# A change to a kernel

A Trainium2 kernel in Tile. Each change is traced through the code before it is run; then its result is given, and at the end why.

## The inputs

From the reference program:

~~~python
kernel_name = 'mk_perceiver_d1_seqx_r2_46bd22'
~~~

The reference program's inputs, by name, type and shape:

~~~text
x: float32 [16, 64, 2048]
ctx_4096: float32 [16, 1601, 2048]
L0_xattn_conv_w: float32 [1, 2, 7]
L0_xattn_bn_gamma: float32 [1]
L0_xattn_bn_beta: float32 [1]
L0_attn_wq: float32 [2048, 2048]
L0_attn_wk: float32 [2048, 512]
L0_attn_wv: float32 [2048, 512]
L0_attn_wo: float32 [2048, 2048]
L0_ffn_gate_w: float32 [8, 2048]
L0_ffn_base_w: float32 [2048, 2048]
L0_ffn_base_b: float32 [2048]
L0_ffn_lora_A: float32 [8, 16, 2048]
L0_ffn_lora_B: float32 [8, 2048, 16]
~~~

## The kernel

This version passes the check below. Lines that stand in the diff are not repeated here, as marked.

~~~python
from contextlib import ExitStack
import numpy as np
import concourse.bass as bass
import concourse.tile as tile
# ... lines 5 to 10 stand in the diff
P = 128
B, S, D = 16, 64, 2048
T = B * S
NC = D // P
# ... lines 15 to 22 stand in the diff
PAD = -3.0e38
C_ID, C_COS, C_SIN, C_MASK, C_SHIFT = 0, 128, 192, 256, 320
N_SHIFT = 390
N_CONST = C_SHIFT + N_SHIFT
def constants():
    c = np.zeros((P, N_CONST), np.float32)
    c[:, C_ID:C_ID + P] = np.eye(P, dtype=np.float32)
    freqs = np.float32(1.0) / np.float32(10000.0) ** (
# ... lines 31 to 44 stand in the diff
    nc = tc.nc
# ... lines 46 to 88 stand in the diff
        nc.scalar.dma_start(out=gsb, in_=gamma.partition_broadcast(P))
        bsb = gp.tile([P, 1], F32, name="bsb")
        nc.scalar.dma_start(out=bsb, in_=beta.partition_broadcast(P))
# ... lines 92 to 98 stand in the diff
                else:
                    nc.vector.scalar_tensor_tensor(
                        band[:, ch, :], shift, w, band[:, ch, :], ALU.mult, ALU.add)
# ... lines 102 to 110 stand in the diff
                    nc.sync.dma_start(out=c[:, :CTX], in_=cT[b, k * P:(k + 1) * P, :])
                    nc.gpsimd.memset(c[:, CTX:], BIG)
                    m8 = tp.tile([P, 4, 8], F32, tag="m8", name=f"m8_{b}_{k}")
                    for r in range(4):
                        nc.vector.max(out=m8[:, r, :], in_=c)
                        nc.vector.match_replace(
                            out=c, in_to_replace=m8[:, r, :], in_values=c, imm_value=GONE)
                    last = tp.tile([P, 72], F32, tag="last", name=f"last_{b}_{k}")
                    nc.scalar.copy(last[:, :S], c[:, :S])
# ... lines 120 to 131 stand in the diff
            v = pooled[:, 1, side, :, :]
            nc.vector.tensor_scalar(v, v, 1.0 / S, S / n, ALU.mult, ALU.mult)
        pz = bank("pz")
        pz4 = pz.rearrange("p (s k b) -> p s k b", s=2, k=NC)
        for ch in range(2):
            nc.tensor.matmul(pz4, band[:, ch, P:2 * P], pooled[:, ch, :, :, :],
                             start=(ch == 0), stop=False)
        for ch in range(2):
            nc.tensor.matmul(pz4[:, :, :NC - 1, :], band[:, ch, :P], pooled[:, ch, :, 1:, :],
# ... lines 141 to 147 stand in the diff
        stat = gp.tile([P, 2, 2], F32, name="stat")
        for what in range(2):
            if what == 0:
                nc.vector.tensor_reduce(part, g2, AX.X, ALU.add)
            else:
                sq = gp.tile([P, 2, NC * B], F32, name="sq")
                for side in range(2):
                    nc.vector.tensor_scalar(
                        g2[:, side, :], g2[:, side, :], stat[:, 0, side:side + 1], None,
                        ALU.subtract)
                nc.vector.tensor_tensor(sq, g2, g2, ALU.mult)
                nc.vector.tensor_reduce(part, sq, AX.X, ALU.add)
            pst = bank(f"pst_{what}")
            nc.tensor.matmul(pst[:, :2], mean_w, part, start=True, stop=True)
            nc.vector.tensor_scalar(stat[:, what, :], pst[:, :2], 1.0 / 16, None, ALU.mult)
        rs = gp.tile([P, 2], F32, name="rs")
        nc.scalar.activation(rs, stat[:, 1, :], AF.Sqrt, bias=eps)
        nc.vector.reciprocal(rs, rs)
        for side in range(2):
            g = g2[:, side, :]
# ... lines 168 to 371 stand in the diff
    import concourse.bacc as bacc
    from concourse.bass_utils import run_bass_kernel_spmd
    a = np.asarray
    ins = {
        "xT": a(x).reshape(T, D).T,
        "cT": a(ctx_4096).transpose(0, 2, 1),
        "cst": constants(),
# ... lines 379 to 388 stand in the diff
        "la": blocks(a(L0_ffn_lora_A).reshape(E * R, D).T)[0],
        "lb": a(L0_ffn_lora_B).transpose(0, 2, 1).reshape(E * R, D),
    }
    nc = bacc.Bacc("TRN2", target_bir_lowering=False, num_devices=1)
    arrays, args = {}, []
    for name, v in ins.items():
        arrays[f"in_{name}_dram"] = v = np.ascontiguousarray(v)
        args.append(nc.dram_tensor(f"in_{name}_dram", v.shape, mybir.dt.from_np(v.dtype),
                                   kind="ExternalInput").ap())
    args.append(nc.dram_tensor("out_0_dram", (D, T), F32, kind="ExternalOutput").ap())
    with tile.TileContext(nc) as tc:
        block_kernel(tc, *args)
    r = run_bass_kernel_spmd(nc, [arrays], core_ids=[0])
    return np.ascontiguousarray(r.results[0]["out_0_dram"].T).reshape(B, S, D)
~~~

## The check

Each version is built for the chip and then run in the instruction-level simulator with its race detector on. The run must end, and the outputs must be finite and agree with the reference within bounds. A version can fail by a data race, a semaphore race, a deadlock, NaN or inf, wrong values, a read of memory that it has not written, or a refusal by the build. The simulator fills memory that was never written with NaN and refuses most reads of bytes that still belong to an earlier tile. Tile gives a tile its slot at its first write; tiles of one tag take their slots in the order in which the code first writes them, while other ready work may be reordered; a deadlock over slots is found when the kernel is built.

## Change 1, to the kernel above

~~~diff
--- before.py
+++ after.py
@@ -5,6 +5,8 @@
 from concourse import mybir
 from concourse._compat import with_exitstack
 F32 = mybir.dt.float32
+F32R = mybir.dt.float32r
+U8 = mybir.dt.uint8
 AF = mybir.ActivationFunctionType
 ALU = mybir.AluOpType
 AX = mybir.AxisListType
@@ -15,8 +17,12 @@
 CTX = 1601
 K_TOP = 38
 HD, NH, NKV = 64, 32, 8
+REPS = NH // NKV
+KP = NKV // 2
 E, R = 8, 16
 HALF = T // 2
+HB = B // 2
+CK = 4
 EPS = 1e-5
 BIG = float(np.finfo(np.float32).max)
 GONE = float(np.finfo(np.float32).min)
@@ -31,14 +37,13 @@
         np.arange(0, HD, 2, dtype=np.float32) / np.float32(HD))
     ang = np.outer(np.arange(S, dtype=np.float32), freqs.astype(np.float32)).astype(np.float32)
     c[:, C_COS:C_COS + S] = np.tile(np.cos(ang).T, (4, 1))
-    c[:, C_SIN:C_SIN + S] = np.tile(np.sin(ang).T, (4, 1))
+    sin = np.sin(ang).T
+    c[:, C_SIN:C_SIN + S] = np.concatenate([-sin, sin, -sin, sin])
     q = np.arange(P)[:, None] % S
     c[:, C_MASK:C_MASK + S] = np.where(np.arange(S)[None, :] > q, np.float32(-1e30), np.float32(0))
     p = np.arange(P)
     c[p, C_SHIFT + p + 131] = 1.0
     return c
-def halves():
-    return [(h, slice(h * HALF, (h + 1) * HALF)) for h in range(2)]
 @with_exitstack
 def block_kernel(ctx: ExitStack, tc: tile.TileContext, xT, cT, cst, cw, gamma, beta,
                  wq, wk, wv, wo, gw, bw, bb, la, lb, outT):
@@ -46,43 +51,31 @@
     PSUM = bass.MemoryType.PSUM
     const = ctx.enter_context(tc.tile_pool(name="const", bufs=1))
     big = ctx.enter_context(tc.tile_pool(name="big", bufs=1))
-    ps = ctx.enter_context(tc.tile_pool(name="ps", bufs=8, space=PSUM))
+    kvp = ctx.enter_context(tc.tile_pool(name="kvp", bufs=1))
+    psj = ctx.enter_context(tc.tile_pool(name="psj", bufs=4, space=PSUM))
+    psa = ctx.enter_context(tc.tile_pool(name="psa", bufs=4, space=PSUM))
     dram = ctx.enter_context(tc.tile_pool(name="dram", bufs=1, space=bass.MemoryType.DRAM))
     def bank(name):
-        return ps.tile([P, 512], F32, tag="ps", name=name)
+        return psa.tile([P, 512], F32, tag="psa", name=name)
+    def jbank(name):
+        return psj.tile([P, 512], F32, tag="psj", name=name)
     mean_w = const.tile([P, P], F32, name="mean_w")
     nc.vector.memset(mean_w, 1.0 / D)
     eps = const.tile([P, 1], F32, name="eps")
     nc.vector.memset(eps, EPS)
-    x1_d = dram.tile([NC, P, T], F32, name="x1_d")
-    def layernorm(pool, dst, src, nm):
-        mean = pool.tile([P, T], F32, tag="ln_mean", name=f"mean_{nm}")
-        rstd = pool.tile([P, T], F32, tag="ln_rstd", name=f"rstd_{nm}")
-        pm = [bank(f"pm_{nm}_{h}") for h, _ in halves()]
-        for k in range(NC):
-            for h, cols in halves():
-                nc.tensor.matmul(pm[h], mean_w, src[:, k, cols], start=(k == 0), stop=(k == NC - 1))
-        for h, cols in halves():
-            nc.scalar.copy(mean[:, cols], pm[h])
-        pv = [bank(f"pv_{nm}_{h}") for h, _ in halves()]
-        for k in range(NC):
-            eng = nc.gpsimd if k % 2 else nc.vector
-            eng.tensor_tensor(dst[:, k, :], src[:, k, :], mean, ALU.subtract)
-            sq = pool.tile([P, T], F32, tag="ln_sq", name=f"sq_{nm}_{k}", bufs=2)
-            nc.scalar.activation(sq, dst[:, k, :], AF.Square)
-            for h, cols in halves():
-                nc.tensor.matmul(pv[h], mean_w, sq[:, cols], start=(k == 0), stop=(k == NC - 1))
-        for h, cols in halves():
-            nc.scalar.activation(rstd[:, cols], pv[h], AF.Sqrt, bias=eps)
-            nc.vector.reciprocal(rstd[:, cols], rstd[:, cols])
-        for k in range(NC):
-            eng = nc.gpsimd if k % 2 else nc.vector
-            eng.tensor_tensor(dst[:, k, :], dst[:, k, :], rstd, ALU.mult)
-    X = big.tile([P, NC, T], F32, tag="A", name="X")
-    F = big.tile([P, NC, T], F32, tag="B", name="F")
+    csb = const.tile([P, C_SHIFT], F32, name="csb")
+    nc.scalar.dma_start(out=csb, in_=cst[:, :C_SHIFT])
+    ident = csb[:, C_ID:C_ID + P]
+    mean0 = const.tile([P, T], F32, name="mean0")
+    std0 = const.tile([P, T], F32, name="std0")
+    rstds = const.tile([P, 2, HALF], F32, name="rstds")
+    gate = const.tile([P, 2, NC, B], F32, name="gate")
+    y_d = [dram.tile([NC, P, HALF], F32, name=f"y_d{h}") for h in range(2)]
+    X = [big.tile([P, NC, HALF], F32, tag=f"half{h}", name=f"X{h}") for h in range(2)]
+    M = kvp.tile([P, 2, NC, HALF], U8, tag="kv", name="M")
     with tc.tile_pool(name="gate", bufs=1) as gp:
-        csb = gp.tile([P, N_CONST], F32, name="csb")
-        nc.scalar.dma_start(out=csb, in_=cst)
+        band_c = gp.tile([P, N_SHIFT], F32, name="band_c")
+        nc.scalar.dma_start(out=band_c, in_=cst[:, C_SHIFT:])
         wsb = gp.tile([P, 14], F32, name="wsb")
         nc.scalar.dma_start(out=wsb, in_=cw.partition_broadcast(P))
         gsb = gp.tile([P, 1], F32, name="gsb")
@@ -92,7 +85,7 @@
         band = gp.tile([P, 2, 3 * P], F32, name="band")
         for ch in range(2):
             for t in range(7):
-                shift = csb[:, C_SHIFT + t:C_SHIFT + t + 3 * P]
+                shift = band_c[:, t:t + 3 * P]
                 w = wsb[:, ch * 7 + t:ch * 7 + t + 1]
                 if t == 0:
                     nc.vector.tensor_scalar(band[:, ch, :], shift, w, None, ALU.mult)
@@ -102,9 +95,30 @@
         pooled = gp.tile([P, 2, 2, NC, B], F32, name="pooled")
         with tc.tile_pool(name="ln1", bufs=1) as lnp, tc.tile_pool(name="top", bufs=2) as tp:
             for k in range(NC):
-                nc.scalar.dma_start(out=X[:, k, :], in_=xT[k * P:(k + 1) * P, :])
-            layernorm(lnp, X, X, "x")
+                for h in range(2):
+                    nc.scalar.dma_start(out=X[h][:, k, :],
+                                        in_=xT[k * P:(k + 1) * P, h * HALF:(h + 1) * HALF])
+            for h in range(2):
+                cols = slice(h * HALF, (h + 1) * HALF)
+                pm = bank(f"pm0_{h}")
+                for k in range(NC):
+                    nc.tensor.matmul(pm, mean_w, X[h][:, k, :], start=(k == 0), stop=(k == NC - 1))
+                nc.scalar.copy(mean0[:, cols], pm)
+                pv = bank(f"pv0_{h}")
+                for k in range(NC):
+                    nc.vector.tensor_tensor(X[h][:, k, :], X[h][:, k, :], mean0[:, cols],
+                                            ALU.subtract)
+                    sq = lnp.tile([P, HALF], F32, tag="sq", name=f"sq0_{h}_{k}", bufs=2)
+                    nc.scalar.activation(sq, X[h][:, k, :], AF.Square)
+                    nc.tensor.matmul(pv, mean_w, sq, start=(k == 0), stop=(k == NC - 1))
+                nc.scalar.activation(std0[:, cols], pv, AF.Sqrt, bias=eps)
+                rstd = lnp.tile([P, HALF], F32, tag="rstd0", name=f"rstd0_{h}")
+                nc.vector.reciprocal(rstd, std0[:, cols])
+                for k in range(NC):
+                    nc.vector.tensor_tensor(X[h][:, k, :], X[h][:, k, :], rstd, ALU.mult)
             for b in range(B):
+                h, b8 = divmod(b, HB)
+                cols = slice(b8 * S, (b8 + 1) * S)
                 sel = tp.tile([P, NC, 72], F32, tag="sel", name=f"sel_{b}")
                 for k in range(NC):
                     c = tp.tile([P, CTX + 2], F32, tag="c", name=f"c_{b}_{k}", bufs=4)
@@ -120,12 +134,14 @@
                     nc.vector.max(out=last[:, S:], in_=c)
                     nc.vector.match_replace(
                         out=sel[:, k, :], in_to_replace=last[:, S:], in_values=last, imm_value=GONE)
-                cols = slice(b * S, (b + 1) * S)
+                Xb = X[h][:, :, cols]
+                nc.vector.tensor_scalar(M[:, h, :, cols], sel[:, :, :S], GONE, None, ALU.is_equal)
+                f = tp.tile([P, NC, S], F32, tag="f", name=f"f_{b}", bufs=1)
                 nc.vector.scalar_tensor_tensor(
-                    F[:, :, cols], sel[:, :, :S], GONE, X[:, :, cols], ALU.is_equal, ALU.mult)
+                    f, sel[:, :, :S], GONE, Xb, ALU.is_equal, ALU.mult)
                 rest = tp.tile([P, NC, S], F32, tag="rest", name=f"rest_{b}", bufs=1)
-                nc.gpsimd.tensor_tensor(rest, X[:, :, cols], F[:, :, cols], ALU.subtract)
-                for side, src in ((0, F[:, :, cols]), (1, rest)):
+                nc.gpsimd.tensor_tensor(rest, Xb, f, ALU.subtract)
+                for side, src in ((0, f), (1, rest)):
                     nc.vector.tensor_reduce(pooled[:, 0, side, :, b], src, AX.X, ALU.max)
                     nc.vector.tensor_reduce(pooled[:, 1, side, :, b], src, AX.X, ALU.add)
         for side, n in ((0, K_TOP), (1, S - K_TOP)):
@@ -141,7 +157,6 @@
                              start=False, stop=False)
             nc.tensor.matmul(pz4[:, :, 1:, :], band[:, ch, 2 * P:], pooled[:, ch, :, :NC - 1, :],
                              start=False, stop=(ch == 1))
-        gate = gp.tile([P, 2, NC, B], F32, name="gate")
         g2 = gate.rearrange("p s k b -> p s (k b)")
         nc.vector.tensor_copy(g2, pz.rearrange("p (s n) -> p s n", s=2))
         part = gp.tile([P, 2], F32, name="part")
@@ -168,204 +183,337 @@
             nc.vector.tensor_scalar(g, g, rs[:, side:side + 1], gsb, ALU.mult, ALU.mult)
             nc.vector.tensor_scalar(g, g, bsb, 0.0, ALU.add, ALU.max)
         nc.scalar.activation(g2, g2, AF.Sigmoid)
-        with tc.tile_pool(name="apply", bufs=2) as ap:
+    nc.vector.tensor_tensor(gate[:, 0], gate[:, 0], gate[:, 1], ALU.subtract)
+    spool = ctx.enter_context(tc.tile_pool(name="spool", bufs=1))
+    wp = ctx.enter_context(tc.tile_pool(name="wp", bufs=3))
+    tp = ctx.enter_context(tc.tile_pool(name="tp", bufs=2))
+    def split(hi, lo, src):
+        nc.scalar.copy(hi, src)
+        nc.vector.tensor_tensor(lo, src, hi.bitcast(F32), ALU.subtract)
+    def weights(src, nm):
+        raw = wp.tile([P, 512], F32, tag="raw", name=f"w_{nm}", bufs=4)
+        nc.sync.dma_start(out=raw, in_=src)
+        hi = wp.tile([P, 512], F32R, tag="hi", name=f"wh_{nm}")
+        lo = wp.tile([P, 512], F32R, tag="lo", name=f"wl_{nm}")
+        split(hi, lo, raw)
+        return hi, lo
+    def product(out, w, x, start, stop):
+        nc.tensor.matmul(out, w[0], x[0], start=start, stop=False)
+        nc.tensor.matmul(out, w[0], x[1], start=False, stop=False)
+        nc.tensor.matmul(out, w[1], x[0], start=False, stop=stop)
+    def operand(h, nm):
+        return tuple(spool.tile([P, NC, HALF], F32R, tag=f"s{i}", name=f"s{i}_{nm}{h}")
+                     for i in range(2))
+    def project(wsrc, xs, nm, last=True):
+        out = jbank(f"pp_{nm}")
+        for c in range(NC // CK):
+            hi, lo = weights(wsrc[:, c * 512:(c + 1) * 512], f"{nm}_{c}")
+            for i in range(CK):
+                k = c * CK + i
+                cols = slice(i * P, (i + 1) * P)
+                product(out, (hi[:, cols], lo[:, cols]), (xs[0][:, k, :], xs[1][:, k, :]),
+                        k == 0, last and k == NC - 1)
+        return out
+    def mixed(h):
+        cols = slice(h * HALF, (h + 1) * HALF)
+        if h == 0:
+            pm, pv = bank(f"pm1_{h}"), bank(f"pv1_{h}")
+        acc = [tp.tile([P, HALF], F32, tag=f"acc{i}", name=f"acc{i}_{h}", bufs=1) for i in range(2)] if h else None
+        for k in range(NC):
+            u = tp.tile([P, HALF], F32, tag="ta", name=f"u_{h}_{k}")
+            for b in range(HB):
+                bc = slice(b * S, (b + 1) * S)
+                g1, g0 = (gate[:, s, k, h * HB + b:h * HB + b + 1] for s in range(2))
+                if b < 4:
+                    nc.scalar.activation(u[:, bc], M[:, h, k, bc], AF.Identity, bias=g0, scale=g1)
+                else:
+                    nc.vector.tensor_scalar(u[:, bc], M[:, h, k, bc], g1, g0, ALU.mult, ALU.add)
+            nc.vector.tensor_tensor(u, u, std0[:, cols], ALU.add)
+            x = X[h][:, k, :]
+            nc.vector.tensor_tensor(x, x, u, ALU.mult)
+            sq = tp.tile([P, HALF], F32, tag="tb", name=f"sq1_{h}_{k}")
+            nc.scalar.activation(sq, x, AF.Square)
+            if h == 0:
+                nc.tensor.matmul(pm, mean_w, x, start=(k == 0), stop=(k == NC - 1))
+                nc.tensor.matmul(pv, mean_w, sq, start=(k == 0), stop=(k == NC - 1))
+            elif k == 0:
+                nc.gpsimd.tensor_copy(acc[0], x)
+                nc.gpsimd.tensor_copy(acc[1], sq)
+            else:
+                nc.gpsimd.tensor_tensor(acc[0], acc[0], x, ALU.add)
+                nc.vector.tensor_tensor(acc[1], acc[1], sq, ALU.add)
+        return (pm, pv) if h == 0 else acc
+    def moments(h, sums):
+        cols = slice(h * HALF, (h + 1) * HALF)
+        if h:
+            pm, pv = bank(f"pm1_{h}"), bank(f"pv1_{h}")
+            nc.tensor.matmul(pm, mean_w, sums[0], start=True, stop=True)
+            nc.tensor.matmul(pv, mean_w, sums[1], start=True, stop=True)
+        else:
+            pm, pv = sums
+        mean, rstd = std0[:, cols], rstds[:, h, :]
+        nc.scalar.copy(mean, pm)
+        t = tp.tile([P, HALF], F32, tag="ta", name=f"m2_{h}")
+        nc.vector.tensor_tensor(t, mean, mean, ALU.mult)
+        nc.vector.tensor_tensor(t, pv, t, ALU.subtract)
+        nc.scalar.activation(t, t, AF.Sqrt, bias=eps)
+        nc.vector.reciprocal(rstd, t)
+        nc.vector.tensor_tensor(mean0[:, cols], mean0[:, cols], mean, ALU.add)
+    def normed(h):
+        for k in range(NC):
+            x = X[h][:, k, :]
+            nc.vector.tensor_tensor(x, x, std0[:, h * HALF:(h + 1) * HALF], ALU.subtract)
+            nc.scalar.dma_start(out=y_d[h][k], in_=x)
+            nc.vector.tensor_tensor(x, x, rstds[:, h, :], ALU.mult)
+    def split_half(src, xs):
+        for k in range(NC):
+            split(xs[0][:, k, :], xs[1][:, k, :], src[:, k, :])
+    def split_heads(Q, xs):
+        for k in range(NC):
+            src = grouped(Q)[:, k // REPS, k % REPS // 2, :, k % 2, :]
+            split(*(v[:, k, :].rearrange("p (b s) -> p b s", s=S) for v in xs), src)
+    cosb, sinb = (csb[:, c:c + S].unsqueeze(1).to_broadcast([P, HB, S]) for c in (C_COS, C_SIN))
+    maskb = csb[:, C_MASK:C_MASK + S].unsqueeze(1).to_broadcast([P, HB, S])
+    def rotated(dst, p, nm):
+        sw = tp.tile([P, HALF], F32, tag="ta", name=f"sw_{nm}")
+        for i in range(4):
+            j = i ^ 1
+            nc.scalar.copy(sw[32 * i:32 * i + 32, :], p[32 * j:32 * j + 32, :])
+        t = tp.tile([P, HALF], F32, tag="tb", name=f"t_{nm}")
+        t, p, sw = (v.rearrange("p (b s) -> p b s", s=S) for v in (t, p, sw))
+        nc.vector.tensor_tensor(t, p, cosb, ALU.mult)
+        nc.gpsimd.tensor_tensor(sw, sw, sinb, ALU.mult)
+        nc.vector.tensor_tensor(dst, t, sw, ALU.add)
+    def keys_values(h, xs, both):
+        KV = kvp.tile([P, 2, 4, HALF], F32, tag="kv", name=f"KV{h}")
+        V, KT = KV[:, 0], KV[:, 1]
+        steps = [(0, 1)] if both else [(0,), (1,)]
+        for step in steps:
+            pk = [jbank(f"pk{h}_{m}") for m in range(4)] if 1 in step else None
+            pv = [(bank if both else jbank)(f"pv{h}_{m}") for m in range(4)] if 0 in step else None
             for k in range(NC):
-                xl = ap.tile([P, T], F32, tag="xl", name=f"xl_{k}", bufs=3)
-                nc.sync.dma_start(out=xl, in_=xT[k * P:(k + 1) * P, :])
-                rest = ap.tile([P, B, S], F32, tag="rest", name=f"rest2_{k}")
-                t = ap.tile([P, B, S], F32, tag="t", name=f"t_{k}")
-                x3 = X[:, k, :].rearrange("p (b c) -> p b c", b=B)
-                f3 = F[:, k, :].rearrange("p (b c) -> p b c", b=B)
-                ga = [gate[:, s, k, :].unsqueeze(2).to_broadcast([P, B, S]) for s in range(2)]
-                nc.gpsimd.tensor_tensor(rest, x3, f3, ALU.subtract)
-                nc.vector.tensor_tensor(t, f3, ga[0], ALU.mult)
-                nc.gpsimd.tensor_tensor(rest, rest, ga[1], ALU.mult)
-                nc.vector.tensor_tensor(t, t, rest, ALU.add)
-                nc.vector.tensor_tensor(x3, t, xl.rearrange("p (b c) -> p b c", b=B), ALU.add)
-                nc.sync.dma_start(out=x1_d[k], in_=X[:, k, :])
-    with tc.tile_pool(name="ln2", bufs=1) as lnp:
-        layernorm(lnp, X, X, "x1")
-    csb = const.tile([P, C_SHIFT], F32, name="csb2")
-    nc.scalar.dma_start(out=csb, in_=cst[:, :C_SHIFT])
-    ident = csb[:, C_ID:C_ID + P]
-    wp = ctx.enter_context(tc.tile_pool(name="wp", bufs=3))
-    def weights(src, nm):
-        w = wp.tile([P, NC, P], F32, tag="w", name=f"w_{nm}")
-        nc.sync.dma_start(out=w, in_=src.rearrange("p (k c) -> p k c", k=NC))
-        return w
-    def project(w, src, nm):
-        out = [bank(f"pp_{nm}_{h}") for h, _ in halves()]
-        for k in range(NC):
-            for h, cols in halves():
-                nc.tensor.matmul(out[h], w[:, k, :], src[:, k, cols],
-                                 start=(k == 0), stop=(k == NC - 1))
-        return out
-    with tc.tile_pool(name="kv", bufs=1) as kvp:
-        V = kvp.tile([P, T // P, NKV * HD], F32, name="V")
-        KT = kvp.tile([P, 4, T], F32, name="KT")
-        QT = big.tile([P, NC * T], F32, tag="B", name="QT")
-        Q7 = QT.rearrange("p (g z y b r s) -> p g z y b r s", g=2, z=2, y=2, b=B, r=2)
-        with tc.tile_pool(name="rope", bufs=2) as rp:
+                x = xs[0][:, k, :], xs[1][:, k, :]
+                first, last = k == 0, k == NC - 1
+                if pk:
+                    w = weights(wk[k], f"k{h}_{k}")
+                    for m in range(4):
+                        cols = slice(m * P, (m + 1) * P)
+                        product(pk[m], [v[:, cols] for v in w], x, first, last)
+                if pv:
+                    w = weights(wv[k], f"v{h}_{k}")
+                    for m in range(4):
+                        cols = slice(m * P, (m + 1) * P)
+                        product(pv[m], [v[:, cols] for v in x], w, first, last)
             for m in range(4):
-                w = weights(wv[m], f"v{m}")
-                for t4 in range(2):
-                    pvv = bank(f"pvv_{m}_{t4}").rearrange("p (t c) -> p t c", t=4)
-                    for t in range(4):
-                        tt = t4 * 4 + t
-                        for k in range(NC):
-                            nc.tensor.matmul(pvv[:, t, :], X[:, k, tt * P:(tt + 1) * P], w[:, k, :],
-                                             start=(k == 0), stop=(k == NC - 1))
-                    nc.scalar.copy(V[:, t4 * 4:t4 * 4 + 4, m * P:(m + 1) * P], pvv)
-            cos, sin = (csb[:, c:c + S].unsqueeze(1).to_broadcast([P, B // 2, S])
-                        for c in (C_COS, C_SIN))
-            def rotated(dst, i, wsrc, nm):
-                w = [weights(wsrc[i + z], f"{nm}{i + z}") for z in range(2)]
-                pr, pi = (project(w[z], X, f"{nm}{i + z}") for z in range(2))
-                for h, cols in halves():
-                    re, im = (v[h].rearrange("p (b s) -> p b s", s=S) for v in (pr, pi))
-                    for z, (a, b, op) in enumerate(((cos, sin, ALU.subtract), (sin, cos, ALU.add))):
-                        ta = rp.tile([P, B // 2, S], F32, tag="ta", name=f"ta_{nm}_{i}_{h}_{z}")
-                        tb = rp.tile([P, B // 2, S], F32, tag="tb", name=f"tb_{nm}_{i}_{h}_{z}")
-                        nc.vector.tensor_tensor(ta, re, a, ALU.mult)
-                        nc.vector.tensor_tensor(tb, im, b, ALU.mult)
-                        nc.gpsimd.tensor_tensor(
-                            dst[z][:, h * (B // 2):(h + 1) * (B // 2), :], ta, tb, op)
-            for i in range(0, 4, 2):
-                rotated([KT[:, i + z, :].rearrange("p (b s) -> p b s", s=S) for z in range(2)],
-                        i, wk, "k")
-            for i in range(0, NC, 2):
-                g, r = divmod(i // 2, 4)
-                rotated([Q7[:, g, z, r // 2, :, r % 2, :] for z in range(2)], i, wq, "q")
-        O = big.tile([P, NC, T], F32, tag="A", name="O")
-        O6 = O.rearrange("p t (h b e s) -> p t h b e s", h=2, e=2, s=S)
-        mask = csb[:, C_MASK:C_MASK + S].unsqueeze(1).to_broadcast([P, B // 2, S])
-        with tc.tile_pool(name="att", bufs=2) as at:
-            for h in range(2):
-                for kv in range(NKV):
-                    g, j = divmod(kv, 4)
-                    rows = slice(32 * j, 32 * j + 32)
-                    for r2 in range(2):
-                        nm = f"{h}_{kv}_{r2}"
-                        psc = bank(f"psc_{nm}").rearrange("p (b s) -> p b s", s=S)
-                        for i in range(B // 2):
-                            b = h * (B // 2) + i
-                            tok = slice(b * S, (b + 1) * S)
-                            for z in range(2):
-                                nc.tensor.matmul(
-                                    psc[:, i, :], Q7[rows, g, z, r2, b].rearrange("p r s -> p (r s)"),
-                                    KT[rows, 2 * g + z, tok], start=(z == 0), stop=(z == 1))
-                        sc = at.tile([P, B // 2, S], F32, tag="sc", name=f"sc_{nm}")
-                        nc.vector.tensor_tensor(sc, psc, mask, ALU.add)
-                        mx = at.tile([P, B // 2], F32, tag="mx", name=f"mx_{nm}")
-                        nc.vector.tensor_reduce(mx, sc, AX.X, ALU.max)
-                        nc.gpsimd.tensor_tensor(
-                            sc, sc, mx.unsqueeze(2).to_broadcast([P, B // 2, S]), ALU.subtract)
-                        nc.scalar.activation(sc, sc, AF.Exp, scale=1.0 / 8)
-                        sm = at.tile([P, B // 2], F32, tag="sm", name=f"sm_{nm}")
-                        nc.vector.tensor_reduce(sm, sc, AX.X, ALU.add)
-                        nc.vector.reciprocal(sm, sm)
-                        nc.gpsimd.tensor_tensor(
-                            sc, sc, sm.unsqueeze(2).to_broadcast([P, B // 2, S]), ALU.mult)
-                        ppt = bank(f"ppt_{nm}").rearrange("p (b n) -> p b n", n=P)
-                        for i in range(4):
-                            nc.tensor.transpose(
-                                ppt[:, i, :], sc[:, 2 * i:2 * i + 2, :].rearrange("p b s -> p (b s)"),
-                                ident)
-                        pt = at.tile([P, 4, P], F32, tag="pt", name=f"pt_{nm}")
-                        nc.scalar.copy(pt, ppt)
-                        for e in range(2):
-                            er = slice(64 * e, 64 * e + 64)
-                            po = bank(f"po_{nm}_{e}")[:, :4 * S].rearrange("p (b s) -> p b s", s=S)
-                            for i in range(4):
-                                for q in range(2):
-                                    nc.tensor.matmul(
-                                        po[64 * q:64 * q + 64, i, :],
-                                        V[er, h * 4 + i, kv * HD:(kv + 1) * HD],
-                                        pt[er, i, q * S:(q + 1) * S], start=True, stop=True)
-                            dst = O6[:, 2 * kv + r2, h, :, e, :]
-                            if e:
-                                nc.scalar.copy(dst, po)
-                            else:
-                                nc.vector.tensor_copy(dst, po)
-    X2 = big.tile([P, NC, T], F32, tag="B", name="X2")
-    with tc.tile_pool(name="oproj", bufs=3) as op:
-        for m in range(NC):
-            w = weights(wo[m], f"o{m}")
-            xl = op.tile([P, T], F32, tag="xl", name=f"x1l_{m}")
-            nc.scalar.dma_start(out=xl, in_=x1_d[m])
-            acc = project(w, O, f"o{m}")
-            for h, cols in halves():
-                nc.vector.tensor_tensor(X2[:, m, cols], acc[h], xl[:, cols], ALU.add)
-    XN = big.tile([P, NC, T], F32, tag="A", name="XN")
-    with tc.tile_pool(name="ln3", bufs=1) as lnp:
-        layernorm(lnp, XN, X2, "x2")
-    with tc.tile_pool(name="ffn", bufs=1) as fp:
-        LB = fp.tile([P, D], F32, name="LB")
-        nc.scalar.dma_start(out=LB, in_=lb)
-        GW = fp.tile([P, NC, E], F32, name="GW")
-        nc.scalar.dma_start(out=GW, in_=gw.rearrange("p (k e) -> p k e", k=NC))
-        BB = fp.tile([P, NC], F32, name="BB")
-        nc.scalar.dma_start(out=BB, in_=bb)
-        NT = T // P
-        pg = bank("pg")[:, :NT * E].rearrange("p (t e) -> p t e", e=E)
+                if pk:
+                    rotated(KT[:, m, :].rearrange("p (b s) -> p b s", s=S), pk[m], f"k{h}_{m}")
+                if pv:
+                    nc.scalar.copy(V[:, m, :], pv[m])
+        return V, KT
+    def grouped(Q):
+        return Q.rearrange("p k t -> p (k t)").rearrange(
+            "p (k y b r s) -> p k y b r s", k=KP, y=2, b=HB, r=2)
+    def queries(h, xs, kp, Q):
+        for r in range(REPS):
+            p = project(wq[kp * REPS + r], xs, f"q{h}_{kp}_{r}")
+            rotated(grouped(Q)[:, kp, r // 2, :, r % 2, :], p, f"q{h}_{kp}_{r}")
+    def attention(h, kp, Q, V, KT):
+        pt = tp.tile([P, 2, 4, 2, P], F32, tag="pt", name=f"pt{h}_{kp}", bufs=1)
+        for e in range(2):
+            er = slice(64 * e, 64 * e + 64)
+            for y in range(2):
+                nm = f"{h}_{kp}_{e}_{y}"
+                psc = bank(f"psc_{nm}").rearrange("p (b s) -> p b s", s=S)
+                for b in range(HB):
+                    tok = slice(b * S, (b + 1) * S)
+                    nc.tensor.matmul(
+                        psc[:, b, :], grouped(Q)[er, kp, y, b].rearrange("p r s -> p (r s)"),
+                        KT[er, kp, tok], start=True, stop=True)
+                sc = tp.tile([P, HB, S], F32, tag="sc", name=f"sc_{nm}")
+                nc.vector.tensor_tensor(sc, psc, maskb, ALU.add)
+                mx = tp.tile([P, HB], F32, tag="mx", name=f"mx_{nm}")
+                nc.vector.tensor_reduce(mx, sc, AX.X, ALU.max)
+                nc.vector.tensor_tensor(
+                    sc, sc, mx.unsqueeze(2).to_broadcast([P, HB, S]), ALU.subtract)
+                nc.scalar.activation(sc, sc, AF.Exp, scale=1.0 / 8)
+                sm = tp.tile([P, HB], F32, tag="sm", name=f"sm_{nm}")
+                nc.vector.tensor_reduce(sm, sc, AX.X, ALU.add)
+                nc.vector.reciprocal(sm, sm)
+                nc.gpsimd.tensor_tensor(
+                    sc, sc, sm.unsqueeze(2).to_broadcast([P, HB, S]), ALU.mult)
+                ppt = bank(f"ppt_{nm}").rearrange("p (b n) -> p b n", n=P)
+                for i in range(4):
+                    nc.tensor.transpose(
+                        ppt[:, i, :], sc[:, 2 * i:2 * i + 2, :].rearrange("p b s -> p (b s)"),
+                        ident)
+                nc.scalar.copy(pt[:, e, :, y, :], ppt)
+        for i2 in range(0, 4, 2):
+            for b2 in range(2):
+                br = slice(64 * b2, 64 * b2 + 64)
+                po = bank(f"po{h}_{kp}_{i2}_{b2}").rearrange("p (i n) -> p i n", i=2)
+                for e in range(2):
+                    kv = 2 * kp + e
+                    for i in range(2):
+                        nc.tensor.matmul(po[64 * e:64 * e + 64, i, :],
+                                         V[br, i2 + i, kv * HD:(kv + 1) * HD],
+                                         pt[br, e, i2 + i, :, :], start=True, stop=True)
+                for y in range(2):
+                    dst = grouped(Q)[:, kp, y, 2 * i2 + b2:2 * i2 + b2 + 3:2]
+                    nc.scalar.copy(dst.rearrange("p b r s -> p b (r s)"),
+                                   po[:, :, y * P:(y + 1) * P])
+    def oproj(h, xs, m, X2):
+        yl = tp.tile([P, HALF], F32, tag="ta", name=f"yl{h}_{m}")
+        nc.scalar.dma_start(out=yl, in_=y_d[h][m])
+        p = project(wo[m], xs, f"o{h}_{m}")
+        nc.vector.tensor_tensor(X2[:, m, :], p, yl, ALU.add)
+    def norm3(h, X2):
+        cols = slice(h * HALF, (h + 1) * HALF)
+        mean, rstd = std0[:, cols], rstds[:, h, :]
+        acc = tp.tile([P, HALF], F32, tag="acc0", name=f"acc3_{h}", bufs=1)
+        for k in range(NC):
+            if k == 0:
+                nc.vector.tensor_copy(acc, X2[:, k, :])
+            else:
+                nc.vector.tensor_tensor(acc, acc, X2[:, k, :], ALU.add)
+        pm = bank(f"pm3_{h}")
+        nc.tensor.matmul(pm, mean_w, acc, start=True, stop=True)
+        nc.scalar.copy(mean, pm)
+        nc.vector.tensor_tensor(mean0[:, cols], mean0[:, cols], mean, ALU.add)
+        acc = tp.tile([P, HALF], F32, tag="acc1", name=f"acc4_{h}", bufs=1)
+        for k in range(NC):
+            x = X2[:, k, :]
+            nc.vector.tensor_tensor(x, x, mean, ALU.subtract)
+            if k == 0:
+                nc.scalar.activation(acc, x, AF.Square)
+            else:
+                sq = tp.tile([P, HALF], F32, tag="tb", name=f"sq3_{h}_{k}")
+                nc.scalar.activation(sq, x, AF.Square)
+                nc.vector.tensor_tensor(acc, acc, sq, ALU.add)
+        pv = bank(f"pv3_{h}")
+        nc.tensor.matmul(pv, mean_w, acc, start=True, stop=True)
+        nc.scalar.activation(rstd, pv, AF.Sqrt, bias=eps)
+        nc.vector.reciprocal(rstd, rstd)
+    def split3(h, X2, xs):
+        for k in range(NC):
+            t = tp.tile([P, HALF], F32, tag="tb", name=f"xn_{h}_{k}")
+            nc.vector.tensor_tensor(t, X2[:, k, :], rstds[:, h, :], ALU.mult)
+            split(xs[0][:, k, :], xs[1][:, k, :], t)
+    BB = const.tile([P, NC], F32, name="BB")
+    nc.scalar.dma_start(out=BB, in_=bb)
+    GW = [const.tile([P, NC * E], F32 if i == 2 else F32R, name=f"GW{i}") for i in range(3)]
+    nc.scalar.dma_start(out=GW[2], in_=gw)
+    split(GW[0], GW[1], GW[2])
+    def experts(h, xs):
+        NT = HALF // P
+        pg = bank(f"pg{h}")
+        for k in range(NC):
+            cols = slice(k * E, (k + 1) * E)
+            product(pg[:E, :], [g[:, cols] for g in GW[:2]], (xs[0][:, k, :], xs[1][:, k, :]),
+                    k == 0, k == NC - 1)
+        lgT = tp.tile([P, HALF], F32, tag="ta", name=f"lgT{h}")
+        nc.scalar.copy(lgT[:E, :], pg[:E, :])
+        pgt = bank(f"pgt{h}")[:, :NT * E].rearrange("p (t e) -> p t e", e=E)
         for t in range(NT):
-            for k in range(NC):
-                nc.tensor.matmul(pg[:, t, :], XN[:, k, t * P:(t + 1) * P], GW[:, k, :],
-                                 start=(k == 0), stop=(k == NC - 1))
-        lg = fp.tile([P, NT, E + 6], F32, name="lg")
+            nc.tensor.transpose(pgt[:, t, :], lgT[:E, t * P:(t + 1) * P], ident[:E, :E])
+        lg = tp.tile([P, NT, E + 6], F32, name=f"lg{h}", tag="lg", bufs=1)
         nc.vector.memset(lg[:, :, E:], PAD)
-        nc.vector.tensor_copy(lg[:, :, :E], pg)
-        m8 = fp.tile([P, NT, 8], F32, name="m8g")
-        two = fp.tile([P, NT, 8], F32, name="two")
+        nc.vector.tensor_copy(lg[:, :, :E], pgt)
+        m8 = tp.tile([P, NT, 8], F32, name=f"m8g{h}", tag="m8g", bufs=1)
+        two = tp.tile([P, NT, 8], F32, name=f"two{h}", tag="two", bufs=1)
         nc.vector.memset(two[:, :, 2:], PAD)
-        sel = fp.tile([P, NT, E + 6], F32, name="selg")
+        sel = tp.tile([P, NT, E + 6], F32, name=f"selg{h}", tag="selg", bufs=1)
         for t in range(NT):
             nc.vector.max(out=m8[:, t, :], in_=lg[:, t, :E])
         nc.vector.tensor_copy(two[:, :, :2], m8[:, :, :2])
         for t in range(NT):
             nc.vector.match_replace(out=sel[:, t, :], in_to_replace=two[:, t, :],
                                     in_values=lg[:, t, :], imm_value=GONE)
-        ex = fp.tile([P, NT, E], F32, name="ex")
+        ex = tp.tile([P, NT, E], F32, name=f"ex{h}", tag="ex", bufs=1)
         nc.vector.tensor_tensor(ex, lg[:, :, :E], m8[:, :, :1].to_broadcast([P, NT, E]),
                                 ALU.subtract)
         nc.scalar.activation(ex, ex, AF.Exp)
         nc.vector.scalar_tensor_tensor(ex, sel[:, :, :E], GONE, ex, ALU.is_equal, ALU.mult)
-        den = fp.tile([P, NT], F32, name="den")
+        den = tp.tile([P, NT], F32, name=f"den{h}", tag="den", bufs=1)
         nc.vector.tensor_reduce(den, ex, AX.X, ALU.add)
         nc.vector.reciprocal(den, den)
         nc.vector.tensor_tensor(ex, ex, den.unsqueeze(2).to_broadcast([P, NT, E]), ALU.mult)
-        wx = fp.tile([P, NT, E, R], F32, name="wx")
+        wx = tp.tile([P, NT, E, R], F32, name=f"wx{h}", tag="ta")
         for t in range(NT):
             nc.vector.tensor_scalar(wx[:, t], ex[:, t].unsqueeze(2).to_broadcast([P, E, R]),
                                     2.0, None, ALU.mult)
-        low = fp.tile([P, T], F32, name="low")
-        pl = project(weights(la, "la"), XN, "la")
-        for h, cols in halves():
-            pw = bank(f"pw_{h}")
-            for i in range(4):
-                nc.tensor.transpose(pw[:, i * P:(i + 1) * P],
-                                    wx[:, h * 4 + i].rearrange("p e r -> p (e r)"), ident)
-            nc.scalar.copy(low[:, cols], pw)
-            nc.vector.tensor_tensor(low[:, cols], low[:, cols], pl[h], ALU.mult)
+        pw = bank(f"pw{h}")
+        for t in range(NT):
+            nc.tensor.transpose(pw[:, t * P:(t + 1) * P],
+                                wx[:, t].rearrange("p e r -> p (e r)"), ident)
+        low = tp.tile([P, HALF], F32, tag="tb", name=f"low{h}")
+        nc.scalar.copy(low, pw)
+        pl = project(la, xs, f"la{h}")
+        nc.vector.tensor_tensor(low, low, pl, ALU.mult)
+        both = tp.tile([P, 2, HALF], F32R, tag="pt", name=f"parts{h}", bufs=1)
+        parts = both[:, 0, :], both[:, 1, :]
+        split(*parts, low)
+        return parts
+    def ffn(h, xs, X2, low):
+        cols = slice(h * HALF, (h + 1) * HALF)
         for m in range(NC):
-            w = weights(bw[m], f"b{m}")
-            acc = [bank(f"pb_{m}_{h}") for h, _ in halves()]
-            for k in range(NC + 1):
-                lhsT = w[:, k, :] if k < NC else LB[:, m * P:(m + 1) * P]
-                for h, cols in halves():
-                    nc.tensor.matmul(acc[h], lhsT, XN[:, k, cols] if k < NC else low[:, cols],
-                                     start=(k == 0), stop=(k == NC))
-            res = fp.tile([P, T], F32, tag="res", name=f"res_{m}", bufs=3)
-            for h, cols in halves():
-                nc.vector.scalar_tensor_tensor(
-                    res[:, cols], acc[h], BB[:, m:m + 1], X2[:, m, cols], ALU.add, ALU.add)
-            nc.scalar.dma_start(out=outT[m * P:(m + 1) * P, :], in_=res)
+            if m % 4 == 0:
+                w = weights(lb[:, m * P:(m + 4) * P], f"lb{h}_{m}")
+            p = project(bw[m], xs, f"b{h}_{m}", last=False)
+            lc = slice(m % 4 * P, (m % 4 + 1) * P)
+            product(p, [v[:, lc] for v in w], low, False, True)
+            res = tp.tile([P, HALF], F32, tag="ta", name=f"res_{h}_{m}")
+            nc.vector.scalar_tensor_tensor(
+                res, p, BB[:, m:m + 1], X2[:, m, :], ALU.add, ALU.add)
+            nc.vector.tensor_tensor(res, res, mean0[:, cols], ALU.add)
+            nc.scalar.dma_start(out=outT[m * P:(m + 1) * P, cols], in_=res)
+    def new_half(h, nm):
+        return big.tile([P, NC, HALF], F32, tag=f"half{h}", name=f"{nm}{h}")
+    moments(0, mixed(0))
+    normed(0)
+    xs = operand(0, "x")
+    split_half(X[0], xs)
+    sums = mixed(1)
+    V, KT = keys_values(0, xs, True)
+    moments(1, sums)
+    normed(1)
+    Q0 = new_half(0, "Q")
+    for kp in range(KP):
+        queries(0, xs, kp, Q0)
+        attention(0, kp, Q0, V, KT)
+    xs = operand(1, "x")
+    split_half(X[1], xs)
+    Q1 = new_half(1, "Q")
+    for kp in range(KP):
+        queries(1, xs, kp, Q1)
+    V, KT = keys_values(1, xs, False)
+    xs = operand(0, "o")
+    split_heads(Q0, xs)
+    X2 = [new_half(0, "X2_"), None]
+    for m in range(NC):
+        oproj(0, xs, m, X2[0])
+        if m % 4 == 3:
+            attention(1, m // 4, Q1, V, KT)
+    norm3(0, X2[0])
+    xs = operand(1, "o")
+    split_heads(Q1, xs)
+    X2[1] = new_half(1, "X2_")
+    for m in range(NC):
+        oproj(1, xs, m, X2[1])
+    xs = operand(0, "f")
+    split3(0, X2[0], xs)
+    low = experts(0, xs)
+    norm3(1, X2[1])
+    ffn(0, xs, X2[0], low)
+    xs = operand(1, "f")
+    split3(1, X2[1], xs)
+    low = experts(1, xs)
+    ffn(1, xs, X2[1], low)
 def blocks(w):
     k, m = w.shape
     return w.reshape(k // P, P, m // P, P).transpose(2, 1, 0, 3).reshape(m // P, P, k)
-def rotary_blocks(w, reps):
-    v = w.reshape(NC, P, 2, 4, reps, HD // 2, 2).transpose(2, 4, 6, 1, 0, 3, 5)
-    return v.reshape(4 * reps, P, D)
+def rotary(w, reps):
+    v = w.reshape(D, KP, 2, reps, HD // 2, 2)
+    return v.transpose(0, 1, 3, 2, 5, 4).reshape(D, NKV * reps * HD)
 def kernel(x, ctx_4096, L0_xattn_conv_w, L0_xattn_bn_gamma, L0_xattn_bn_beta, L0_attn_wq,
            L0_attn_wk, L0_attn_wv, L0_attn_wo, L0_ffn_gate_w, L0_ffn_base_w, L0_ffn_base_b,
            L0_ffn_lora_A, L0_ffn_lora_B):
@@ -379,10 +527,11 @@
         "cw": a(L0_xattn_conv_w).reshape(1, 14),
         "gamma": a(L0_xattn_bn_gamma).reshape(1, 1),
         "beta": a(L0_xattn_bn_beta).reshape(1, 1),
-        "wq": rotary_blocks(a(L0_attn_wq), NH // NKV),
-        "wk": rotary_blocks(a(L0_attn_wk), 1),
-        "wv": blocks(a(L0_attn_wv)),
-        "wo": blocks(a(L0_attn_wo)),
+        "wq": blocks(rotary(a(L0_attn_wq), REPS)),
+        "wk": rotary(a(L0_attn_wk), 1).reshape(NC, P, NKV * HD),
+        "wv": a(L0_attn_wv).reshape(NC, P, NKV * HD),
+        "wo": blocks(a(L0_attn_wo).reshape(KP, 2, REPS, HD, D).transpose(0, 2, 1, 3, 4)
+                     .reshape(D, D)),
         "gw": a(L0_ffn_gate_w).reshape(E, NC, P).transpose(2, 1, 0).reshape(P, NC * E),
         "bw": blocks(a(L0_ffn_base_w).T),
         "bb": a(L0_ffn_base_b).reshape(NC, P).T,
~~~

### Trace

1. Hunks in order.
 - Constants: `F32R`, `U8`, `REPS=4`, `KP=4`, `HB=8`, `CK=4`; signed sine rows.
 - Pools: `ps` (8 banks) becomes `psj` and `psa`, 4 banks each; X becomes two tiles, tags `half0/half1`; U8 mask `M` on tag `kv`; `mean0`, `std0`, `rstds`, `gate` in const; DRAM `y_d0/1`.
 - Gate stage: `band_c`, per-half layernorm, `f`, mask write.
 - Body: `split`/`product` with F32R pairs, `mixed`, `moments`, `normed`, keys, queries, attention, oproj, `norm3`, experts, ffn, and a new driver.
 - Host: `rotary`, `wk`/`wv` as [16,128,512], permuted `wo`.

2. Gate stage. `band_c` holds columns 320 to 709; `band_c[:, t:t+384]` ends at 390 for t=6, equal to `N_SHIFT`. At b=0, h=0 and cols 0:64; at b=15, h=1 and cols 448:512. `f` and `rest` are complete before `pooled` reads them. `M` is written for all 16 b, so both halves are covered.

3. Does the algebra of `mixed` keep x1? The old value is f*g0 + rest*g1 + x. With x = xn*std + mean0, it is xn*(g_sel + std) + mean0. The code sets `gate[:, 0]` to the difference and computes M*diff + gate1 + std0, times X. That is x1 - mean0, a shift constant per token. `moments` takes E[x²]-mean², reuses `std0[:, cols]` for the mean after `mixed(h)` has read it, and adds that mean into `mean0`. `y_d` gets the centred value; `norm3` adds its own mean; `ffn` adds `mean0` back. Complete.

4. Rotary. `rotary` orders columns as (kp, rep, e, z, 32), so each 128-block has quadrants re, im, re, im. `sw` takes quadrant i from i^1; sine rows are -sin, sin, -sin, sin. Row re: re*cos - im*sin; row im: im*cos + re*sin. Correct. `p` is in PSUM, but `t = p*cosb` has only one PSUM input and GpSimd reads only `sw` and `sinb`, both in SBUF.

5. Keys and values. `wk[k]` is [128,512]; `pk[m]` gets features of kp=m by 512 tokens. `pv[m]` has lhsT = token columns m*128 and rhs 512 wide, one bank. V[:, m] then holds batches 2m and 2m+1 on partitions 0-63 and 64-127.

6. Attention, h=0, kp=0, e=1, y=0. lhsT is `grouped(Q)[64:128, 0, 0, b]`, 64x128; KT[64:128, 0, tok] is 64x64. All eight b of one `psc` use one row tile, and e=0 has another tile. The Trainium skill warns that two row tiles writing one bank collide. Could `po` do that? Each `po` is made per `b2`, so `br` is fixed inside it; e alters only the column tile. That warning is not met. `start=True` groups are single matmuls on disjoint columns or quadrants, so cleared written-bits lose no partial sum.

7. Output placement. For i2=2, b2=1 the slice is 5:8:2, batches 5 and 7, matching 2*(i2+i)+b2. `po` is [128,2,256], and `y*P:(y+1)*P` chooses the rep pair. Q for this kp was fully read by the `psc` matmuls, since `pt` needs them. O rows are e*64+d in block kp*4+rep; `wo` is transposed to (kp, rep, e, d). `split_heads` at k=15 reads kp=3, y=1, r=1. Indices agree.

8. PSUM slots. `mixed(0)` holds two psa banks, released in `moments(0)`. `mixed(1)` holds SBUF accumulators only, so `keys_values(0, xs, True)` can take 4 psj and 4 psa. `moments(1)` follows, once V is copied out. `keys_values(1, False)` uses four psj for V, then four for K. No cycle.

9. SBUF slots. `half0`: X0 (last read by split), Q0, X2_0. `half1`: X1, Q1, X2_1. `s0/s1`: x0, x1 (through `keys_values(1)`), o0, o1, f0, f1; each successor's first write follows the last reader in code. `kv`: M, last read in `mixed(1)`, then KV0, then KV1 after attention(0). `pt` in the experts comes after attention(1), and `parts0` dies with ffn(0), ahead of `parts1`.

10. Is `lb` in `ffn` a lock-up? Its hi and lo stay live over four `project` calls, 16 further weight pairs, with 3 slots per tag. Allocation takes a free slot rather than a fixed turn: the other two serve the 16 chunks, each freed after its products. The next `lb` pair is first written after the old one's last product in code. The raw tile is freed by `split`. It proceeds.

11. Space in bytes. const: 512+32+1280+4096+4096+4096+2048+64+1536 = 17760. big 65536, kv 16384, spool 65536, wp 10*2048 = 20480. tp: ta 4096, tb 4096, acc0/acc1 4096, pt 8192, sc 4096, mx and sm 128, lg 224, m8g 128, two 128, selg 224, ex 128, den 32 = 25568. Total 211264. The Trainium skill puts usable SBUF at about 208 KiB; about 1,600 remain. The gate stage is far smaller: gp about 11 KiB, ln1 6 KiB and top about 44 KiB above 99680.

12. F32R operands. Every product operand is written by `split` as F32R: hi by ScalarE, lo by VectorE from src minus hi. The omitted lo*lo term is negligible. Outputs of `product` start at partition 0. The router uses `pg[:8]`, copied into `lgT[:8]`; only `[:8]` is read by the transposes against an 8x8 identity. `lg`, `two`, `wx` are fully written before reads.

13. Names. `GW0..2` and `y_d0/1` have distinct names in bufs=1 pools without a tag. Were they one tag, `split(GW[0], GW[1], GW[2])` would stick; the printed lines give no common name, so separate slots are read here. `csb` is loaded before the mask, cosine and identity reads.

14. PSUM engine pairs and DRAM: `y_d` is written by `normed(h)` and read in `oproj(h)` as tracked tiles, and tile dependencies order both. Output rows are written once per half.

15. Weighing: no certain fault was found. The riskiest items are the margin of about 1,600 bytes, closed by the sum in step 11, and the long-lived `lb` pair, closed by `bufs=3` with two slots left for chunks that free themselves. The forecast is a pass.

Verdict before the run: it passes the check (chance of passing: 77 in 100).

### Result

The version passed the check.

## Why change 1 passed

A near version deadlocked:

~~~text
DeadlockException: Deadlock detected!
Tile lg1_14580 (needed by I-14581, InstMemset from kernel.py::410) is waiting for a slot of tag 'lg' of pool 'tp' (bufs=1); all of that tag's slots are held by lg0_12953.
Tile two1_14584 (needed by I-14585, InstMemset from kernel.py::414) is waiting for a slot of tag 'two' of pool 'tp' (bufs=1); all of that tag's slots are held by two0_12957.
Tile KV0_4998 (needed by I-5591, InstTensorTensor from kernel.py::279) is waiting for a slot of tag 'kv' of pool 'kvp' (bufs=1); all of that tag's slots are held by M_86.
[cut]
~~~

From that version to this one (the hunks that bear on the fault; one other is left out):

~~~diff
--- before.py
+++ after.py
@@ -217,6 +217,7 @@
     def mixed(h):
         cols = slice(h * HALF, (h + 1) * HALF)
-        pm, pv = bank(f"pm1_{h}"), bank(f"pv1_{h}")
-        acc = [tp.tile([P, HALF], F32, tag=f"acc{i}", name=f"acc{i}_{h}", bufs=1) for i in range(2)]
+        if h == 0:
+            pm, pv = bank(f"pm1_{h}"), bank(f"pv1_{h}")
+        acc = [tp.tile([P, HALF], F32, tag=f"acc{i}", name=f"acc{i}_{h}", bufs=1) for i in range(2)] if h else None
         for k in range(NC):
             u = tp.tile([P, HALF], F32, tag="ta", name=f"u_{h}_{k}")
@@ -242,7 +243,13 @@
                 nc.gpsimd.tensor_tensor(acc[0], acc[0], x, ALU.add)
                 nc.vector.tensor_tensor(acc[1], acc[1], sq, ALU.add)
+        return (pm, pv) if h == 0 else acc
+    def moments(h, sums):
+        cols = slice(h * HALF, (h + 1) * HALF)
         if h:
-            nc.tensor.matmul(pm, mean_w, acc[0], start=True, stop=True)
-            nc.tensor.matmul(pv, mean_w, acc[1], start=True, stop=True)
+            pm, pv = bank(f"pm1_{h}"), bank(f"pv1_{h}")
+            nc.tensor.matmul(pm, mean_w, sums[0], start=True, stop=True)
+            nc.tensor.matmul(pv, mean_w, sums[1], start=True, stop=True)
+        else:
+            pm, pv = sums
         mean, rstd = std0[:, cols], rstds[:, h, :]
         nc.scalar.copy(mean, pm)
@@ -460,10 +469,11 @@
     def new_half(h, nm):
         return big.tile([P, NC, HALF], F32, tag=f"half{h}", name=f"{nm}{h}")
-    mixed(0)
+    moments(0, mixed(0))
     normed(0)
     xs = operand(0, "x")
     split_half(X[0], xs)
+    sums = mixed(1)
     V, KT = keys_values(0, xs, True)
-    mixed(1)
+    moments(1, sums)
     normed(1)
     Q0 = new_half(0, "Q")
~~~

The riskiest reuse is tag `kv` of `kvp`, with `bufs=1`: `M` and `KV0` share its only slot. `M` is still read by `M[:, h, k, bc]` in `mixed(1)`. The passing driver calls `sums = mixed(1)` before `V, KT = keys_values(0, xs, True)`, so every reader of `M` precedes the first write of `KV0`.

The near version called `keys_values` first. Its message says `KV0_4998` waits for `kv`, held by `M_86`. The rest of the cycle is likely, since the message does not name it. `rotated` fills `sw` in tag `ta` (two slots) and frees it only after the add into `KT`, which needs `KV0`. The `u` tiles of `mixed(1)` use `ta` too and must follow the four `sw` tiles. So `M` cannot be released. The `lg` and `two` waits in the message are later tiles behind that block.

Moving `mixed(1)` forward is safe for PSUM because it now returns `acc`. Banks `pm1_1` and `pv1_1` are first written in `moments(1, sums)`, after the four `psa` banks of `pv0_m` were requested.

The deciding rule has two parts. The check's text says that one tag's tiles are first written in code order. The message shows the other part: `KV0` cannot start while `M`, whose readers in `mixed(1)` are still to come, holds the slot.

The trace in hindsight. The forecast was right. Step 9 decided it: `M` is "last read in `mixed(1)`, then KV0"; step 8 settled the banks. Step 9 did not follow tag `ta`, through which the reverse order likely locks. The sums in step 11 recount to 211264 bytes with about 1,600 left, and step 10's 16 weight pairs are right. Step 13 rested on a guess about how the `GW` list tiles are tagged, and step 10 on free-slot allocation; the result settles that neither stopped the build. Whether a chip run is clean is not run.

To carry over. When two tiles share a `bufs=1` tag, check that every reader of the first stands before the first write of the second in code, and follow the other tags those readers share with the blocked writer.
